# A change to a kernel

A Trainium2 kernel in Tile for eight cores. Each change is traced through the code before it is run; then its result is given, and at the end why.

## The inputs

From the reference program:

~~~python
kernel_name = 'mk_audio_tower_d1_tok_audfeat1024_r4_acee5c'
~~~

The reference program's inputs, by name, type and shape, before any split over the cores:

~~~text
x: bfloat16 [128, 125, 256]
L0_tok_Wv: bfloat16 [256, 256]
L0_tok_bv: bfloat16 [256]
L0_tok_Wo: bfloat16 [256, 256]
L0_tok_bo: bfloat16 [256]
L0_tok_decay_w: bfloat16 [32]
L0_attn_log_dt: bfloat16 [256]
L0_attn_log_A_real: bfloat16 [256, 32]
L0_attn_A_imag: bfloat16 [256, 32]
L0_attn_C: bfloat16 [256, 32, 2]
L0_attn_D: bfloat16 [256]
L0_ffn_rW1: bfloat16 [256, 1024]
L0_ffn_rb1: bfloat16 [1024]
L0_ffn_rW2: bfloat16 [1024, 1024]
L0_ffn_rb2: bfloat16 [1024]
L0_ffn_rW3: bfloat16 [1024, 8]
L0_ffn_rb3: bfloat16 [8]
L0_ffn_eW1: bfloat16 [8, 256, 1024]
L0_ffn_eb1: bfloat16 [8, 1024]
L0_ffn_eW2: bfloat16 [8, 1024, 256]
L0_ffn_eb2: bfloat16 [8, 256]
~~~

## The kernel

This version passes the check below.

~~~python
import math
from contextlib import ExitStack
import numpy as np
import concourse.bass as bass
from concourse import mybir
F32 = mybir.dt.float32
F16 = mybir.dt.float16
BF16 = mybir.dt.bfloat16
ALU = mybir.AluOpType
ACT = mybir.ActivationFunctionType
AX = mybir.AxisListType
T_IN = 125
T = 126
D = 256
NB = 16
E = 8
CAP = 19
H = 1024
GB = 4
NG = NB // GB
GT = GB * T
SL = E * CAP
MAGIC = 12582912.0
TWO_PI = 6.2831850
KSC = 512.0
def input_shard_spec():
    ax = ("core_a", "core_b", "hbm")
    return {
        "x": (ax, None, None),
        "L0_attn_log_dt": (ax,),
        "L0_attn_log_A_real": (ax, None),
        "L0_attn_A_imag": (ax, None),
        "L0_attn_C": (ax, None, None),
        "L0_attn_D": (ax,),
    }
def _consts():
    f = np.arange(T) + 0.5
    ang = 2 * np.pi * np.outer(np.arange(T), f) / (2 * T)
    fc, fs = np.cos(ang), -np.sin(ang)
    c16 = np.zeros((128, 2 * 128 + 4 * T), np.float16)
    c16[:, 0:128] = np.eye(128)
    c16[:T, 128:128 + T] = np.triu(np.ones((T, T)), 1)
    c16[:T, 256:] = np.concatenate([fc, fs, fc.T, fs.T], axis=1)
    cf = np.zeros((128, 32 + T), np.float32)
    cf[:, 0:19] = np.arange(CAP) - 1000.0
    cf[:, 19] = -0.5
    cf[:, 20] = math.pi / 2
    for q in range(4):
        cf[32 * q:32 * q + 32, 24 + q] = 1.0
    cf[:, 32:] = np.arange(T)
    sel = np.kron(np.eye(4), np.ones((1, 32)))
    return c16, cf, sel
def kernel(tc, ins, outs):
    nc = tc.nc
    out = outs[0]
    import ml_dtypes
    bf = ml_dtypes.bfloat16
    c16_np, cf_np, sel_np = _consts()
    c_f16 = nc.inline_tensor(c16_np, name="c_f16")
    c_bf = nc.inline_tensor(np.eye(128).astype(bf), name="c_bf")
    c_f = nc.inline_tensor(cf_np, name="c_f")
    c_s = nc.inline_tensor(sel_np.astype(bf), name="c_s")
    c_z = nc.inline_tensor(np.zeros((256,), bf), name="c_z")
    x = ins["x"]
    g_ = lambda k: ins["L0_" + k]
    V = nc.vector
    mult, add, sub = ALU.mult, ALU.add, ALU.subtract
    with (
        tc.sbuf_pool(name="cst", bufs=1) as cp,
        tc.sbuf_pool(name="wrk", bufs=2) as wp,
        tc.psum_pool(name="ps", bufs=1) as pp,
        tc.tile_pool(name="dr", bufs=1, space=bass.MemoryType.DRAM) as dp,
        ExitStack() as late_stack,
    ):
        ph_stack = ExitStack()
        ph = ph_stack.enter_context(tc.sbuf_pool(name="ph", bufs=1))
        def se_ps(shape, dt=F32, name="se"):
            return pp.tile(shape, dt, name=name, tag="se", bufs=4)
        def mm_ps(shape, dt=F32, name="mm"):
            return pp.tile(shape, dt, name=name, tag="mm", bufs=3)
        def tp_ps(shape, dt, name="tp"):
            return pp.tile(shape, dt, name=name, tag="tp", bufs=1)
        ld = nc.sync.dma_start
        la = ph.tile([128, 8], BF16, name="la")
        ai = ph.tile([128, 8], BF16, name="ai")
        cc_ = ph.tile([128, 8, 2], BF16, name="cc_")
        ldt = ph.tile([4, 8], BF16, name="ldt")
        sel = ph.tile([4, 128], BF16, name="sel")
        cfs = cp.tile([128, 32 + T], F32, name="cfs")
        wbuf = dp.tile([288], BF16, name="wbuf")
        wb = wbuf[:]
        w_in = g_("tok_decay_w")
        flat = lambda k, off, dims: bass.AP(g_(k), off, dims)
        zs = c_z[0:125]
        wo = ph.tile([128, 2, D], BF16, name="wo")
        wv = ph.tile([128, 2, D], BF16, name="wv")
        idb = cp.tile([128, 128], BF16, name="idb")
        wt = cp.tile([T_IN, T], BF16, name="wt")
        wtr = ph.tile([T_IN, T], BF16, name="wtr")
        x_sb = ph.tile([T_IN, NB, D], BF16, name="x_sb")
        c16 = cp.tile([128, 256 + 4 * T], F16, name="c16")
        idh = c16[:, 0:128]
        ustr = c16[:, 128:256]
        dft = [c16[:T, 256 + i * T:256 + (i + 1) * T] for i in range(4)]
        rows = ph.tile([1, 640], BF16, name="rows")
        bvc = ph.tile([128, 2], BF16, name="bvc")
        brow = ph.tile([96, 128], BF16, name="brow")
        nc.scalar.dma_start(ldt[:], flat("attn_log_dt", 0, [[1, 4], [4, 8]]))
        ld(sel[:], c_s[:, :])
        nc.scalar.dma_start(la[:], flat("attn_log_A_real", 0, [[1, 128], [128, 8]]))
        ld(cfs[:], c_f[:, :])
        nc.scalar.dma_start(ai[:], flat("attn_A_imag", 0, [[1, 128], [128, 8]]))
        ld(bass.AP(wb.tensor, wb.offset, [[157, 2], [1, 125]]), bass.AP(zs.tensor, 0, [[125, 2], [1, 125]]))
        ld(wbuf[125:157], w_in[:])
        ld(idb[:], c_bf[:, :])
        ld(wo[:], g_("tok_Wo")[:, :].rearrange("(a p) k -> p a k", p=128))
        ld(wv[:], g_("tok_Wv")[:, :].rearrange("(a p) d -> p a d", p=128))
        ld(x_sb[:, 0:GB], x[0:GB].rearrange("b t d -> t b d"))
        nc.scalar.dma_start(wtr[:], bass.AP(wb.tensor, wb.offset + 32, [[1, T_IN], [1, T]]))
        ld(cc_[:], flat("attn_C", 0, [[2, 128], [256, 8], [1, 2]]))
        ld(c16[:], c_f16[:, :])
        gl = nc.gpsimd.dma_start
        gl(bvc[:], g_("tok_bv")[:].rearrange("(a p) -> p a", p=128))
        gl(rows[:, 0:256], g_("tok_bo")[:].unsqueeze(0))
        gl(rows[:, 512:544], w_in[:].unsqueeze(0))
        gl(rows[:, 256:288], g_("attn_D")[:].unsqueeze(0))
        for g in range(1, NG):
            ld(x_sb[:, g * GB:(g + 1) * GB], x[g * GB:(g + 1) * GB].rearrange("b t d -> t b d"))
        ld(rows[:, 544:552], g_("ffn_rb3")[:].unsqueeze(0))
        ld(brow[0:8], g_("ffn_rb1")[:].rearrange("(m p) -> m p", p=128))
        ld(brow[8:16], g_("ffn_rb2")[:].rearrange("(m p) -> m p", p=128))
        ld(brow[16:80], g_("ffn_eb1")[:, :].rearrange("e (m p) -> (e m) p", p=128))
        ld(brow[80:96], g_("ffn_eb2")[:, :].rearrange("e (m p) -> (e m) p", p=128))
        rw1 = cp.tile([128, 2, H], BF16, name="rw1")
        ld(rw1[:], g_("ffn_rW1")[:, :].rearrange("(k p) h -> p k h", p=128))
        rw2 = cp.tile([128, 8, H], BF16, name="rw2")
        rw3 = cp.tile([128, 8, E], BF16, name="rw3")
        ew1 = cp.tile([128, E, 2, H], BF16, name="ew1")
        ew2 = cp.tile([128, E, 8, D], BF16, name="ew2")
        def load_big():
            V.tensor_copy(rw2[0:1, 0, 0:1], ksl[0:1, 0:1])
            for k in range(8):
                ld(rw2[:, k], g_("ffn_rW2")[k * 128:(k + 1) * 128, :])
            ld(rw3[:], g_("ffn_rW3")[:, :].rearrange("(k p) e -> p k e", p=128))
            for e in range(E):
                ld(ew1[:, e], g_("ffn_eW1")[e].rearrange("(k p) h -> p k h", p=128))
                ld(ew2[:, e], g_("ffn_eW2")[e].rearrange("(k p) d -> p k d", p=128))
        ones = cp.tile([1, 128], F16, name="ones")
        V.memset(ones[:], 1.0)
        G = nc.gpsimd
        dtp = se_ps([128, 8], name="dtp")
        nc.tensor.matmul(dtp[:], lhsT=sel[:], rhs=ldt[:], start=True, stop=True)
        sp = ph.tile([128, 28, 8], F32, name="sp")
        cnt = [0]
        def S():
            cnt[0] += 1
            return sp[:, cnt[0] - 1]
        dt, eA, na, b, th, tau = S(), S(), S(), S(), S(), S()
        nc.scalar.activation(dt, dtp[:], ACT.Exp)
        nc.scalar.activation(eA, la[:], ACT.Exp)
        V.tensor_tensor(na, eA, dt, mult)
        V.scalar_tensor_tensor(th, ai[:], 1.0 / (2 * math.pi), dt, mult, mult)
        BIG = [128, 8, T]
        lg_ = cfs[:, 32:32 + T].unsqueeze(1).to_broadcast(BIG)
        bt = lambda nm, d=F32: ph.tile(BIG, d, name=nm)
        th_b, na_b, rr = bt("th_b"), bt("na_b"), bt("rr")
        fr, ab = th_b, rr
        en, cs, sn = bt("en", F16), bt("cs", F16), bt("sn", F16)
        vr, vi = cs, sn
        G.tensor_tensor(na_b[:], na.unsqueeze(2).to_broadcast(BIG), lg_, mult)
        V.tensor_tensor(th_b[:], th.unsqueeze(2).to_broadcast(BIG), lg_, mult)
        nc.scalar.activation(tau, na, ACT.Tanh, scale=0.5)
        fr1, s1, sb_ = S(), S(), S()
        V.tensor_scalar(fr1, th, MAGIC, MAGIC, add, sub)
        V.tensor_scalar(rr[:], th_b[:], MAGIC, MAGIC, add, sub)
        V.tensor_tensor(fr1, th, fr1, sub)
        V.tensor_tensor(fr[:], th_b[:], rr[:], sub)
        woT = ph.tile([128, 2, D], BF16, name="woT")
        wtp = tp_ps([128, 2, D], BF16)
        for a in range(2):
            for k in range(2):
                nc.tensor.transpose(wtp[:, k, a * 128:(a + 1) * 128], wo[:, a, k * 128:(k + 1) * 128], idb[:])
        nc.scalar.copy(woT[:], wtp[:])
        nc.scalar.activation(en[:], na_b[:], ACT.Exp, scale=-1.0)
        V.scalar_tensor_tensor(ab[:], fr[:], -1.0, fr[:], mult, ALU.max)
        wr0 = wtr[:]
        V.tensor_copy(wt[:], bass.AP(wr0.tensor, wr0.offset + T - 1, [list(wr0.ap[0]), [-1, T]]))
        wcp = mm_ps([128, 2, D], name="wcp")
        for dch in range(2):
            for k in range(2):
                nc.tensor.matmul(
                    wcp[:, dch], lhsT=wv[:, k, dch * 128:(dch + 1) * 128], rhs=woT[:, k],
                    start=(k == 0), stop=(k == 1),
                )
        wct = ph.tile([128, 2, D], F16, name="wct")
        bcp = mm_ps([1, D], name="bcp")
        for k in range(2):
            nc.tensor.matmul(bcp[:], lhsT=bvc[:, k:k + 1], rhs=woT[:, k], start=(k == 0), stop=(k == 1))
        nc.scalar.activation(sn[:], fr[:], ACT.Sin, scale=TWO_PI)
        nc.scalar.activation(s1, fr1, ACT.Sin, scale=TWO_PI / 2)
        nc.scalar.activation(sb_, fr1, ACT.Sin, scale=TWO_PI)
        nc.scalar.activation(cs[:], ab[:], ACT.Sin, scale=-TWO_PI, bias=cfs[:, 20:21])
        nc.scalar.copy(wct[:], wcp[:])
        em, ee, zr, zi, t1, t2, t3, t4, den = S(), S(), S(), S(), S(), S(), S(), S(), S()
        cr, ci, wr_, wi_, CR, CI = S(), S(), S(), S(), S(), S()
        V.tensor_scalar(t1, tau, 1.0, None, add)
        V.reciprocal(t1, t1)
        V.scalar_tensor_tensor(em, tau, -2.0, t1, mult, mult)
        V.tensor_scalar(ee, em, 1.0, None, add)
        V.tensor_tensor(den, eA, eA, mult)
        V.tensor_tensor(t3, ai[:], ai[:], mult)
        V.tensor_tensor(den, den, t3, add)
        V.reciprocal(den, den)
        V.tensor_scalar(den, den, 2.0 * KSC, None, mult)
        V.tensor_tensor(cr, cc_[:, :, 0], den, mult)
        V.tensor_tensor(ci, cc_[:, :, 1], den, mult)
        V.tensor_tensor(t2, s1, s1, mult)
        V.tensor_tensor(t2, t2, ee, mult)
        V.scalar_tensor_tensor(zr, t2, -2.0, em, mult, add)
        V.tensor_tensor(zi, ee, sb_, mult)
        V.tensor_tensor(t1, zi, ai[:], mult)
        V.tensor_tensor(t2, zr, eA, mult)
        V.tensor_tensor(wr_, t1, t2, sub)
        V.tensor_tensor(t3, zi, eA, mult)
        V.tensor_tensor(t4, zr, ai[:], mult)
        V.scalar_tensor_tensor(wi_, t3, -1.0, t4, mult, sub)
        V.tensor_tensor(t1, cr, wr_, mult)
        V.tensor_tensor(t2, ci, wi_, mult)
        V.tensor_tensor(CR, t1, t2, sub)
        V.tensor_tensor(t3, cr, wi_, mult)
        V.tensor_tensor(t4, ci, wr_, mult)
        V.scalar_tensor_tensor(CI, t3, -1.0, t4, mult, sub)
        crb = ph.tile([128, 8, 4], F16, name="crb")
        cib = ph.tile([128, 8, 4], F16, name="cib")
        mq = cfs[:, 24:28].unsqueeze(1).to_broadcast([128, 8, 4])
        V.tensor_tensor(crb[:], CR.unsqueeze(2).to_broadcast([128, 8, 4]), mq, mult)
        V.tensor_tensor(cib[:], CI.unsqueeze(2).to_broadcast([128, 8, 4]), mq, mult)
        sw = ph.tile([1, 1], F32, name="sw")
        V.tensor_reduce(sw[:], rows[:, 512:544], AX.X, add)
        bc = ph.tile([1, D], F16, name="bc")
        V.scalar_tensor_tensor(bc[:], bcp[:], sw[:], rows[:, 0:256], mult, add)
        V.tensor_tensor(vi[:], en[:], sn[:], mult)
        V.tensor_tensor(vr[:], en[:], cs[:], mult)
        ksl = ph.tile([T, 64], F16, name="ksl")
        ksa = ph.tile([T, 8, 64], F16, name="ksa")
        ks = ph.tile([T, 2, D], F16, name="ks")
        def k_spectrum():
            ktp = mm_ps([T, 32], name="ktp")
            for hh in range(8):
                o = ktp[:, 4 * hh:4 * hh + 4]
                nc.tensor.matmul(o, lhsT=vr[:, hh], rhs=crb[:, hh], start=True, stop=False)
                nc.tensor.matmul(o, lhsT=vi[:, hh], rhs=cib[:, hh], start=False, stop=True)
            kts = ph.tile([T, 32], F16, name="kts")
            V.tensor_scalar(kts[:], ktp[:], 1.0 / KSC, None, mult)
            V.scalar_tensor_tensor(kts[0:1], ktp[0:1], 1.0 / KSC, rows[:, 256:288], mult, add)
            khp = mm_ps([T, 2, 32], name="khp")
            for c in range(2):
                nc.tensor.matmul(khp[:, c], lhsT=dft[c], rhs=kts[:], start=True, stop=True)
            V.tensor_scalar(ksl[:], khp[:].rearrange("p c h -> p (c h)"), 1.0 / T, None, mult)
            with tc.collective(replica_groups=[list(range(8))], shared_outs=[ksa[:]], sems=1) as cc:
                cc.remote_dma_broadcast_einops(ksa[:], ksl[:], remote_sem=cc.sems[0], repeat="R p f -> S p R f")
                cc.wait_inc(cc.sems[0], 16, acquire=[ksa[:]])
        def ks_merge():
            V.tensor_copy(ks[:].rearrange("p c (r h) -> p c r h", r=8), ksa[:].rearrange("p r (c h) -> p c r h", c=2))
        bia = cp.tile([128, 96], F32, name="bia")
        nb1 = cp.tile([128, E, 8], F32, name="nb1")
        b1h = cp.tile([128, E, 8], F16, name="b1h")
        rb3 = cp.tile([1, GB, E], F16, name="rb3")
        def biases():
            btp = tp_ps([128, 96], BF16)
            nc.tensor.transpose(btp[:], brow[:], idb[:96, :96])
            nc.scalar.copy(bia[:], btp[:])
            G.tensor_scalar(nb1[:].rearrange("p e m -> p (e m)"), bia[:, 16:80], -1.0, None, mult)
            G.tensor_copy(b1h[:].rearrange("p e m -> p (e m)"), bia[:, 16:80])
            G.tensor_copy(rb3[:], rows[:, 544:552].unsqueeze(1).to_broadcast([1, GB, E]))
        h_sb = cp.tile([T, NB, D], F32, name="h_sb")
        usa = ph.tile([T, 8, 2, 2, D], F16, name="usa")
        ev = [0]
        def evac_relu(dst, src, bias):
            ev[0] += 1
            if ev[0] % 2:
                nc.scalar.activation(dst, src, ACT.Relu, bias=bias)
            else:
                nc.vector.tensor_scalar(dst, src, bias, 0.0, ALU.add, ALU.max)
        def evac_copy(dst, src):
            ev[0] += 1
            if ev[0] % 2:
                nc.scalar.copy(dst, src)
            else:
                nc.vector.tensor_copy(dst, src)
        def ln(src, norm_src, dst, nm):
            st = wp.tile([T, 2, 6], F32, name="st" + nm)
            mv = wp.tile([T, 2, 2], F32, name="mv" + nm)
            rs = wp.tile([T, 2], F32, name="rs" + nm)
            for i in range(2):
                V.bn_stats(st[:, i], src[:, i])
                V.bn_aggr(mv[:, i], st[:, i])
            G.tensor_scalar(rs[:], mv[:, :, 1], 1e-5, None, add)
            G.tensor_tensor(rs[:], rs[:], cfs[:T, 19:20].to_broadcast([T, 2]), ALU.pow)
            for i in range(2):
                V.tensor_scalar(dst[:, i], norm_src[:, i], mv[:, i, 0:1], rs[:, i:i + 1], sub, mult)
        ztok = {}
        zTs = {}
        lt = None
        def a1(c):
            sT = wp.tile([128, 2, 2, T], F16, name="sT")
            sps = se_ps([128, 2, 2, T], name="sps")
            for k in range(2):
                for i in range(2):
                    nc.tensor.matmul(sps[:, k, i], lhsT=x_sb[:, 2 * c + i, k * 128:(k + 1) * 128], rhs=wt[:], start=True, stop=True)
            nc.scalar.copy(sT[:], sps[:])
            return sT
        def a2(c, sT):
            hp = se_ps([T, 2, D], name="hp")
            for i in range(2):
                nc.tensor.matmul(hp[:, i], lhsT=ones[:, :T], rhs=bc[:], start=True, stop=False)
                for k in range(2):
                    nc.tensor.matmul(hp[:, i], lhsT=sT[:, k, i], rhs=wct[:, k], start=False, stop=(k == 1))
            hs = h_sb[:, 2 * c:2 * c + 2]
            nc.scalar.copy(hs, hp[:])
            u = wp.tile([T, 2, D], F16, name="u")
            ln(hp, hs, u, "a")
            return u
        def a3(c, u):
            for q in range(2):
                up = mm_ps([T, 2, D], name="up")
                nc.tensor.matmul(up[:], lhsT=dft[q], rhs=u[:], start=True, stop=True)
                if q:
                    V.tensor_copy(usa[:, c, q], up[:])
                else:
                    nc.scalar.copy(usa[:, c, q], up[:])
        def b1(c):
            us_ = usa[:, c].rearrange("p a b d -> p (a b) d")
            pa = ph.tile([T, 2, 2, D], F16, name="pa", bufs=2)
            pb = ph.tile([T, 2, 2, D], F16, name="pb", bufs=2)
            V.tensor_tensor(pa[:].rearrange("p a b d -> p (a b) d"), us_, ks[:, 0].unsqueeze(1).to_broadcast([T, 4, D]), mult)
            V.tensor_tensor(pb[:].rearrange("p a b d -> p (a b) d"), us_, ks[:, 1].unsqueeze(1).to_broadcast([T, 4, D]), mult)
            yr = ph.tile([T, 2, D], F16, name="yr", bufs=2)
            yi = ph.tile([T, 2, D], F16, name="yi", bufs=2)
            G.tensor_tensor(yi[:], pa[:, 1], pb[:, 0], add)
            V.tensor_tensor(yr[:], pa[:, 0], pb[:, 1], sub)
            return yr, yi
        def b2(c, y):
            g = c // 2
            if c % 2 == 0:
                ztok[g] = wp.tile([T, GB, D], F16, name="zt", bufs=4)
                zTs[g] = wp.tile([128, 2, GT], F16, name="zT", bufs=3)
            yp = se_ps([T, 2, D], name="yp")
            nc.tensor.matmul(yp[:], lhsT=dft[2], rhs=y[0][:], start=True, stop=False)
            nc.tensor.matmul(yp[:], lhsT=dft[3], rhs=y[1][:], start=False, stop=True)
            hs = h_sb[:, 2 * c:2 * c + 2]
            V.tensor_tensor(hs, yp[:], hs, add)
            o = 2 * (c % 2)
            ln(hs, hs, ztok[g][:, o:o + 2], "b")
        def b3(c):
            g = c // 2
            zt, zT = ztok[g], zTs[g]
            o = 2 * (c % 2)
            tp = tp_ps([128, 2, 2, T], F16)
            for k in range(2):
                for i in range(2):
                    nc.tensor.transpose(tp[:, k, i], zt[:, o + i, k * 128:(k + 1) * 128], idh[:T, :T])
            nc.scalar.copy(zT[:, :, o * T:(o + 2) * T], tp[:].rearrange("p k b t -> p k (b t)"))
        def gen_b(cs_):
            ys = {}
            n = len(cs_)
            for j in range(n + 2):
                if 0 <= j - 2 < n:
                    b3(cs_[j - 2])
                    yield
                if j < n:
                    ys[j] = b1(cs_[j])
                    yield
                if 0 <= j - 1 < n:
                    b2(cs_[j - 1], ys[j - 1])
                    yield
        h2s = {}
        def gen_r(g):
            zT = zTs[g]
            h1 = wp.tile([128, 8, GT], F16, name="h1", bufs=1)
            for m in range(8):
                ps = mm_ps([128, GT], name="l1")
                for k in range(2):
                    nc.tensor.matmul(ps[:], lhsT=rw1[:, k, m * 128:(m + 1) * 128], rhs=zT[:, k], start=(k == 0), stop=(k == 1))
                evac_relu(h1[:, m], ps[:], bia[:, m:m + 1])
                yield
            h2 = wp.tile([128, 8, GT], F16, name="h2", bufs=1)
            h2s[g] = h2
            for m in range(8):
                ps = mm_ps([128, GT], name="l2")
                for k in range(8):
                    nc.tensor.matmul(ps[:], lhsT=rw2[:, k, m * 128:(m + 1) * 128], rhs=h1[:, k], start=(k == 0), stop=(k == 7))
                    if k in (1, 3, 5):
                        yield
                if g < 2:
                    nc.scalar.activation(h2[:, m], ps[:], ACT.Relu, bias=bia[:, 8 + m:9 + m])
                else:
                    evac_relu(h2[:, m], ps[:], bia[:, 8 + m:9 + m])
                yield
        rt = {}
        def gen_post(g):
            h2 = h2s[g]
            lp = tp_ps([T, GB, E], F32, name="lp")
            nc.tensor.matmul(lp[:], lhsT=ones[:, :T], rhs=rb3[:], start=True, stop=False, skip_group_check=True)
            for i in range(GB):
                for k in range(8):
                    nc.tensor.matmul(lp[:, i], lhsT=h2[:, k, i * T:(i + 1) * T], rhs=rw3[:, k], start=False, stop=(k == 7), skip_group_check=True)
            lg = wp.tile([T, GB, E], F32, name="lg")
            V.tensor_copy(lg[:], lp[:])
            m8 = wp.tile([T, GB, 8], F32, name="m8")
            for i in range(GB):
                V.max(m8[:, i], lg[:, i])
            mask = wp.tile([T, GB, E], F16, name="mask")
            V.tensor_tensor(mask[:], lg[:], m8[:, :, 1:2].to_broadcast([T, GB, E]), ALU.is_ge)
            V.tensor_tensor(lg[:], lg[:], m8[:, :, 0:1].to_broadcast([T, GB, E]), ALU.subtract)
            ex = wp.tile([T, GB, E], F32, name="ex")
            nc.scalar.activation(ex[:], lg[:], ACT.Exp)
            yield
            pp_ = tp_ps([T, GB, E], F32, name="pos")
            nc.tensor.matmul(pp_[:], lhsT=ustr[:T, :T], rhs=mask[:], start=True, stop=True)
            sm = wp.tile([T, GB], F32, name="smx")
            V.tensor_reduce(sm[:], ex[:], AX.X, ALU.add)
            V.reciprocal(sm[:], sm[:])
            gate = wp.tile([T, GB, E], F16, name="gate")
            V.tensor_tensor(gate[:], ex[:], sm[:].unsqueeze(2).to_broadcast([T, GB, E]), ALU.mult)
            pm = wp.tile([T, GB, E], F32, name="pm")
            V.scalar_tensor_tensor(pm[:], mask[:], -1000.0, pp_[:], ALU.mult, ALU.add)
            P = wp.tile([T, GB, E, CAP], F16, name="P")
            Gt = wp.tile([T, GB, E, CAP], F16, name="G")
            pmb = pm[:].rearrange("p b e -> p (b e)").unsqueeze(2).to_broadcast([T, GB * E, CAP])
            gtb = gate[:].rearrange("p b e -> p (b e)").unsqueeze(2).to_broadcast([T, GB * E, CAP])
            V.tensor_tensor(P[:].rearrange("p b e s -> p (b e) s"), pmb, cfs[:T, 0:19].unsqueeze(1).to_broadcast([T, GB * E, CAP]), ALU.is_equal)
            G.tensor_tensor(Gt[:].rearrange("p b e s -> p (b e) s"), P[:].rearrange("p b e s -> p (b e) s"), gtb, ALU.mult)
            rt[g] = (P, Gt)
            yield
        xds, gts, eos = {}, {}, {}
        def gen_head(g):
            P, Gt = rt[g]
            xd = xds[g] = lt.tile([128, 2, E, GB, CAP], F16, name="xd")
            zt = ztok[g]
            for c in range(2):
                for k in range(2):
                    dpp = se_ps([128, 2, E, CAP], name="dpp")
                    for i in range(2):
                        b = 2 * c + i
                        nc.tensor.matmul(dpp[:, i], lhsT=zt[:, b, k * 128:(k + 1) * 128], rhs=P[:, b].rearrange("p e s -> p (e s)"), start=True, stop=True)
                    evac_copy(xd[:, k, :, 2 * c:2 * c + 2, :], dpp[:].rearrange("p b e s -> p e b s"))
                    yield
            GTt = gts[g] = lt.tile([76, GB, 2, T], F16, name="GT")
            gp = tp_ps([76, GB, 2, T], F16)
            for i in range(GB):
                for hf in range(2):
                    nc.tensor.transpose(gp[:, i, hf], Gt[:, i, 4 * hf:4 * hf + 4].rearrange("p e s -> p (e s)"), idh[:T, :T])
            evac_copy(GTt[:], gp[:])
            yield
        NSL = GB * CAP
        def gen_e(g):
            xd = xds[g]
            eo = eos[g] = lt.tile([128, 2, GB, E, CAP], F16, name="eo")
            hids = {}
            def l1(e, mh):
                if mh == 0:
                    hids[e] = lt.tile([128, 8, NSL], F16, name="hid", bufs=3)
                hid = hids[e]
                hps = mm_ps([128, 4, NSL], name="hps")
                for m4 in range(4):
                    m = mh * 4 + m4
                    for k in range(2):
                        nc.tensor.matmul(hps[:, m4], lhsT=ew1[:, e, k, m * 128:(m + 1) * 128], rhs=xd[:, k, e].rearrange("p b s -> p (b s)"), start=(k == 0), stop=(k == 1))
                if mh == 0:
                    V.tensor_tensor(hid[:, 0:4], hps[:], nb1[:, e, 0:4].unsqueeze(2).to_broadcast([128, 4, NSL]), ALU.max)
                else:
                    for m4 in range(4):
                        m = 4 + m4
                        nc.scalar.activation(hid[:, m], hps[:, m4], ACT.Relu, bias=bia[:, 16 + e * 8 + m:17 + e * 8 + m])
            def l2(e, dch):
                hid = hids[e]
                eps_ = se_ps([128, GB, CAP], name="eps")
                for k in range(8):
                    nc.tensor.matmul(eps_[:].rearrange("p b s -> p (b s)"), lhsT=ew2[:, e, k, dch * 128:(dch + 1) * 128], rhs=hid[:, k], start=(k == 0), stop=(k == 7))
                V.tensor_scalar(eo[:, dch, :, e], eps_[:], ec[:, e, dch:dch + 1], None, ALU.add)
            l1(0, 0)
            yield
            l1(0, 1)
            yield
            for e in range(E):
                for q in range(2):
                    if e + 1 < E:
                        l1(e + 1, q)
                        yield
                for q in range(2):
                    l2(e, q)
                    yield
        def gen_tail(g):
            eo, GTt = eos[g], gts[g]
            for c in range(2):
                et = tp_ps([76, 2, 2, 2, 128], F16)
                es = lt.tile([76, 2, 2, 2, 128], F16, name="es")
                for i in range(2):
                    for hf in range(2):
                        for dch in range(2):
                            nc.tensor.transpose(et[:, i, hf, dch], eo[:, dch, 2 * c + i, 4 * hf:4 * hf + 4].rearrange("p e s -> p (e s)"), idh[:])
                nc.scalar.copy(es[:, 0], et[:, 0])
                V.tensor_copy(es[:, 1], et[:, 1])
                yield
                op = se_ps([T, 2, D], name="op")
                for i in range(2):
                    for hf in range(2):
                        nc.tensor.matmul(op[:, i], lhsT=GTt[:, 2 * c + i, hf], rhs=es[:, i, hf].rearrange("p a d -> p (a d)"), start=(hf == 0), stop=(hf == 1))
                b0 = g * GB + 2 * c
                og = lt.tile([T, 2, D], BF16, name="og")
                V.tensor_tensor(og[:], op[:], h_sb[:, b0:b0 + 2], add)
                every = lt.tile([T, 8, 2 * D], BF16, name="every")
                with tc.collective(replica_groups=[list(range(8))], shared_outs=[every[:]], sems=1) as cc:
                    cc.remote_dma_broadcast_einops(
                        every[:], og[:].rearrange("p b d -> p (b d)"), remote_sem=cc.sems[0], repeat="R p f -> S p R f"
                    )
                    cc.wait_inc(cc.sems[0], 16, acquire=[every[:]])
                for r in range(8):
                    nc.sync.dma_start(
                        out[r * NB + b0:r * NB + b0 + 2].rearrange("b t d -> t b d"),
                        every[:, r].rearrange("p (b d) -> p b d", b=2),
                    )
                yield
        ec = cp.tile([128, E, 2], F32, name="ec")
        def gen_init_e():
            ecp = se_ps([128, E, 2], name="ecp")
            for e in range(E):
                for dch in range(2):
                    for k in range(4):
                        nc.tensor.matmul(ecp[:, e, dch:dch + 1], lhsT=ew2[:, e, k, dch * 128:(dch + 1) * 128], rhs=b1h[:, e, k:k + 1], start=(k == 0), stop=(k == 3))
            V.tensor_tensor(ec[:].rearrange("p e d -> p (e d)"), ecp[:].rearrange("p e d -> p (e d)"), bia[:, 80:96], add)
            yield
        def gen_swap():
            nonlocal lt
            ph_stack.close()
            lt = late_stack.enter_context(tc.sbuf_pool(name="late", bufs=2, reuse_waits="tile"))
            yield
        def seq(*fs):
            for f in fs:
                yield from f()
        def weave(main, bg, every, first=0):
            for n, _ in enumerate(main):
                if bg is not None and n >= first and (n - first) % every == 0:
                    next(bg, None)
        def drain(bg):
            for _ in bg:
                pass
        sT_, u_ = {}, {}
        for j in range(8 + 3):
            if j < 8:
                sT_[j] = a1(j)
            if j == 1:
                k_spectrum()
                load_big()
            if 0 <= j - 3 < 8:
                a3(j - 3, u_.pop(j - 3))
            if 0 <= j - 1 < 8:
                u_[j - 1] = a2(j - 1, sT_.pop(j - 1))
            if j == 6:
                biases()
            if j == 8:
                ks_merge()
        bb = gen_b(list(range(8)))
        for _ in range(3 * 2 + 1):
            next(bb)
        weave(gen_r(0), bb, 4, 2)
        b_rest = bb
        bb = seq(lambda: b_rest, lambda: gen_post(0), gen_init_e, gen_swap, lambda: gen_head(0))
        weave(gen_r(1), bb, 2)
        drain(bb)
        bb = gen_post(1)
        weave(gen_e(0), bb, 8, 2)
        drain(bb)
        bb = seq(lambda: gen_tail(0), lambda: gen_head(1))
        weave(gen_r(2), bb, 4, 2)
        drain(bb)
        bb = gen_post(2)
        weave(gen_e(1), bb, 8, 2)
        drain(bb)
        bb = seq(lambda: gen_tail(1), lambda: gen_head(2))
        weave(gen_r(3), bb, 4, 2)
        drain(bb)
        bb = seq(lambda: gen_post(3), lambda: gen_head(3))
        weave(gen_e(2), bb, 4, 2)
        drain(bb)
        bb = gen_tail(2)
        weave(gen_e(3), bb, 4, 2)
        drain(bb)
        drain(gen_tail(3))
~~~

## The check

Each version is built for the chip and then run in the instruction-level simulator with its race detector on. The run must end, and the outputs must be finite and agree with the reference within bounds. A version can fail by a data race, a semaphore race, a deadlock, NaN or inf, wrong values, a read of memory that it has not written, or a refusal by the build. The simulator fills memory that was never written with NaN and refuses most reads of bytes that still belong to an earlier tile. Tile gives a tile its slot at its first write; tiles of one tag take their slots in the order in which the code first writes them, while other ready work may be reordered; a deadlock over slots is found when the kernel is built.

## Change 1, to the kernel above

~~~diff
--- before.py
+++ after.py
@@ -546,45 +546,47 @@
         def drain(bg):
             for _ in bg:
                 pass
-        sT_, u_ = {}, {}
-        for j in range(8 + 3):
-            if j < 8:
-                sT_[j] = a1(j)
-            if j == 1:
-                k_spectrum()
-                load_big()
-            if 0 <= j - 3 < 8:
-                a3(j - 3, u_.pop(j - 3))
-            if 0 <= j - 1 < 8:
-                u_[j - 1] = a2(j - 1, sT_.pop(j - 1))
-            if j == 6:
-                biases()
-            if j == 8:
-                ks_merge()
-        bb = gen_b(list(range(8)))
-        for _ in range(3 * 2 + 1):
-            next(bb)
-        weave(gen_r(0), bb, 4, 2)
-        b_rest = bb
-        bb = seq(lambda: b_rest, lambda: gen_post(0), gen_init_e, gen_swap, lambda: gen_head(0))
-        weave(gen_r(1), bb, 2)
-        drain(bb)
-        bb = gen_post(1)
-        weave(gen_e(0), bb, 8, 2)
-        drain(bb)
-        bb = seq(lambda: gen_tail(0), lambda: gen_head(1))
-        weave(gen_r(2), bb, 4, 2)
-        drain(bb)
-        bb = gen_post(2)
-        weave(gen_e(1), bb, 8, 2)
-        drain(bb)
-        bb = seq(lambda: gen_tail(1), lambda: gen_head(2))
-        weave(gen_r(3), bb, 4, 2)
-        drain(bb)
-        bb = seq(lambda: gen_post(3), lambda: gen_head(3))
-        weave(gen_e(2), bb, 4, 2)
-        drain(bb)
-        bb = gen_tail(2)
-        weave(gen_e(3), bb, 4, 2)
-        drain(bb)
-        drain(gen_tail(3))
+        ET = mybir.EngineType
+        with tc.manual_schedule(engines={ET.PE, ET.Activation, ET.DVE, ET.Pool}):
+            sT_, u_ = {}, {}
+            for j in range(8 + 3):
+                if j < 8:
+                    sT_[j] = a1(j)
+                if j == 1:
+                    k_spectrum()
+                    load_big()
+                if 0 <= j - 3 < 8:
+                    a3(j - 3, u_.pop(j - 3))
+                if 0 <= j - 1 < 8:
+                    u_[j - 1] = a2(j - 1, sT_.pop(j - 1))
+                if j == 6:
+                    biases()
+                if j == 8:
+                    ks_merge()
+            bb = gen_b(list(range(8)))
+            for _ in range(3 * 2 + 1):
+                next(bb)
+            weave(gen_r(0), bb, 4, 2)
+            b_rest = bb
+            bb = seq(lambda: b_rest, lambda: gen_post(0), gen_init_e, gen_swap, lambda: gen_head(0))
+            weave(gen_r(1), bb, 2)
+            drain(bb)
+            bb = gen_post(1)
+            weave(gen_e(0), bb, 8, 2)
+            drain(bb)
+            bb = seq(lambda: gen_tail(0), lambda: gen_head(1))
+            weave(gen_r(2), bb, 4, 2)
+            drain(bb)
+            bb = gen_post(2)
+            weave(gen_e(1), bb, 8, 2)
+            drain(bb)
+            bb = seq(lambda: gen_tail(1), lambda: gen_head(2))
+            weave(gen_r(3), bb, 4, 2)
+            drain(bb)
+            bb = seq(lambda: gen_post(3), lambda: gen_head(3))
+            weave(gen_e(2), bb, 4, 2)
+            drain(bb)
+            bb = gen_tail(2)
+            weave(gen_e(3), bb, 4, 2)
+            drain(bb)
+            drain(gen_tail(3))
~~~

### Trace

1. The diff is one hunk. It adds `ET = mybir.EngineType` and wraps the whole closing driver, from `sT_, u_ = {}, {}` to `drain(gen_tail(3))`, in `tc.manual_schedule(engines={ET.PE, ET.Activation, ET.DVE, ET.Pool})`. Its loops, indices, weave periods, shapes, tags and `bufs` are the same text as before, indented. The DMA issuer (sync) is not in the set. What may alter is the order in which the four compute engines take their instructions; the set-up code above the block stays outside.

2. What does the name do? Its body is not printed. The plain reading is that each listed engine runs its instructions in the order in which the code emits them, with no priority reordering. The Trainium skill describes the engines as separate instruction streams synchronised by semaphores, so an instruction waiting at the head of such a stream holds everything behind it there. On that reading the question is: does any tile's first write stand, in emission order, before the last reader of the tile whose slot it needs? Formerly ready work could move past such a write; now it cannot on these engines. Each tag taken up below is checked for that.

3. Prologue, tag `sT` (2 slots). At trip j, `a1(j)` writes sT j, then `a2(j-1)` reads sT j-1. At j=2, sT 2 needs sT 0, which was read at trip 1. At j=7, sT 7 needs sT 5, read at trip 6. At j=8 to 10 no sT is made. Tag `u` (2 slots): at trip j `a3(j-3)` reads u j-3 before `a2(j-1)` writes u j-1, and those two share a slot. At j=3, u 0 is read and then u 2 is written into its place. The order of those two lines closes it.

4. PSUM tags `se` and `mm` (4 and 3 slots). `sps`, `hp`, `up`, `yp`, `dpp`, `eps`, `op` and `ecp` are evacuated in the same function call that fills them. In `gen_r` an `l2` tile stays open across `if k in (1, 3, 5): yield`, but the background pieces there (`gen_b`, `gen_post`, `gen_init_e`, `gen_head`, `gen_tail`) take only `se` and `tp`. No `mm` tile is opened inside an open one, so these cycles do not arise from `mm` or `se` alone.

5. The collective in `k_spectrum` at j=1: a core sends `ksl` and waits for `ksa`. The inputs of the send are emitted earlier, and every core runs the same text. The engine carrying the wait is not visible, but the wait needs only sends that each core emits ahead of it. It can cost time and shows no cycle.

6. Background `gen_b`: number its 24 yields. 1 b1(0), 2 b1(1), 3 b2(0), 4 b3(0), 5 b1(2), 6 b2(1), 7 b3(1), 8 b1(3), and so on to 16 b3(4), 17 b1(6), 18 b2(5), 19 b3(5), 20 b1(7), 21 b2(6), 22 b3(6), 23 b2(7), 24 b3(7). Seven are taken by `for _ in range(3 * 2 + 1)`. `gen_r` yields 8 + 8*4 = 40 times, so `weave(gen_r(0), bb, 4, 2)` steps at n=2,6,...,38, ten times. 17 are then done.

7. Tag `zT` (3 slots): zT 3 is first written by b3(6), number 22, inside the weave of `gen_r(1)`. It needs zT 0, read only by layer one of `gen_r(0)`, which has been emitted in full. That is in order. `yr`, `yi`, `pa`, `pb` (2 slots): b1(j+1) follows b2(j-1) in the list, so these hold too.

8. Tag `h2` has `bufs=1`. `gen_r(1)` writes h2 of group 1; who last reads h2 of group 0? `gen_post(0)`, through `nc.tensor.matmul(lp[:, i], lhsT=h2[:, k, ...])`. The weave `weave(gen_r(1), bb, 2)` steps at n=0,2,4,... The steps give: n=0 b2(5), n=2 b3(5), n=4 b1(7), n=6 b2(6), n=8 b3(6), n=10 b2(7), n=12 b3(7), n=14 first part of `gen_post(0)`.

9. On the main side of that weave, n=0 to 7 are the eight layer-one trips. For m=0 of layer two, n=8, 9, 10 are the yields at k=1, 3, 5. After k=7 comes `nc.scalar.activation(h2[:, m], ps[:], ACT.Relu, ...)`, since g=1 is below 2, and then the yield n=11. So ACT's first write of h2 1 is emitted before n=11, and the readers of h2 0 are emitted at n=14. With one slot, that ACT instruction must wait for PE's `lp` matmuls.

10. Could PE reach `lp` anyway, while ACT stands still? Between them PE has b3(7)'s four transposes (n=12) and the first six matmuls of m=1. The m=1 tile is the next `mm` tile after m=0, and three slots hold m=0, m=1 and one already evacuated, so `mm` does not stop PE there. The transposes can run once b3(6)'s `tp` copy, emitted at n=8 before the stuck write, is done.

11. `lp` itself is `tp_ps([T, GB, E], F32, name="lp")`, tag `tp`, `bufs=1`. It needs b3(7)'s tile released, and its reader is `nc.scalar.copy(zT[:, :, o * T:(o + 2) * T], tp[:]...)`, an ACT instruction emitted at n=12, behind the ACT write of n=11. The cycle is: ACT write of h2 1 waits for PE `lp` matmuls; `lp` waits for the `tp` slot; the slot waits for ACT's copy; that copy stands behind the ACT write. Nothing outside the four engines breaks it. In the free schedule the copy could pass the blocked write, which is how the unwrapped text ran.

12. Remaining places. h1 (1 slot): group g+1 writes after all of group g's layer two, in order. h2 2 and h2 3: `gen_post(1)` and `gen_post(2)` are drained in `gen_e` before `gen_r(2)` and `gen_r(3)`, so only group 0 to 1 is out of order. `gen_swap` closes `ph` after `b_rest` has ended, and no later piece names a `ph` tile. No arithmetic, shape or operand changes, so a value fault has no source.

13. Forecast: the fixed order makes a certain slot cycle between ACT and PE over `h2` and `tp`, met at `gen_r(1)` m=0. It should be found while the build allocates slots, before any simulation. The remaining doubt is whether `manual_schedule` really fixes emission order, which rests on its name.

Verdict before the run: it deadlocks (chance of passing: 7 in 100).

### Result

The version deadlocked.

~~~text
concourse.bass_interp.DeadlockException: Deadlock detected!
Tile h2_938 (needed by I-969, InstActivation from kernel.py::396) is waiting for a slot of tag 'h2' (without tag= or offset=, a tile's tag is its name) of pool 'wrk' (bufs=1); all of that tag's slots are held by h2_704.
Tile lp_983 (needed by I-984, InstMatmult from kernel.py::404) is waiting for a slot of tag 'tp' of pool 'ps' (bufs=1); all of that tag's slots are held by tp_973.
If the tiles on a line above must be live at the same time, raise bufs= for their tag or give some of them another tag.
Core 0, ins I-978, InstTensorCopy from kernel.py::363 deadlocked waiting for instruction I-969, InstActivation from kernel.py::396 to start in instruction I-978
Core 0, ins I-985, InstMatmult from kernel.py::407 deadlocked waiting for instruction I-984, InstMatmult from kernel.py::404 to start in instruction I-985
Core 0, ins I-986, InstMatmult from kernel.py::407 deadlocked waiting for instruction I-984, InstMatmult from kernel.py::404 to start in instruction I-986
Core 0, ins I-986, InstMatmult from kernel.py::407 deadlocked waiting for instruction I-985, InstMatmult from kernel.py::407 to start in instruction I-986
Core 0, ins I-987, InstMatmult from kernel.py::407 deadlocked waiting for instruction I-986, InstMatmult from kernel.py::407 to start in instruction I-987
Core 0, ins I-989, InstMatmult from kernel.py::407 deadlocked waiting for instruction I-984, InstMatmult from kernels/tile
~~~

## Trying a fix

Steps 8 to 11 found it: `h2_938` (I-969, bufs=1) waits for `h2_704`, and `lp_983` (I-984) waits for `tp_973`. The repair must emit `gen_post(0)` before that `h2` write. Placing it ahead of `b_rest` does so without another slot.

~~~diff
--- before.py
+++ after.py
@@ -569,5 +569,5 @@
             weave(gen_r(0), bb, 4, 2)
             b_rest = bb
-            bb = seq(lambda: b_rest, lambda: gen_post(0), gen_init_e, gen_swap, lambda: gen_head(0))
+            bb = seq(lambda: gen_post(0), lambda: b_rest, gen_init_e, gen_swap, lambda: gen_head(0))
             weave(gen_r(1), bb, 2)
             drain(bb)
~~~

The `lp` matmuls now come at n=0, after all of `gen_r(0)` and before the first write of the second `h2`. `gen_post(0)` needs nothing from the later `gen_b` pieces, and those still end before `gen_swap`. Space and arithmetic are unchanged. The `tp`, `zT`, `P`, `hid` and late-pool slots are also released in emission order. The risk left is a fault around the collectives or pool swap under fixed order. Chance of passing: 88 in 100.

The patched version passed the check.

The pass confirms that the earlier place for `gen_post(0)` removes the cycle with all four engines still in the set and one slot each for `h2` and `tp`; the patched version was not run on a chip. The patch cures the fault and drops no part of the change. `b_rest` now follows both parts of `gen_post(0)`, so b3(7) moves from n=12 to n=16. The try's "must" is too strict: as the message suggests, a second slot for `h2`, if SBUF has room for it, would also let that write go ahead.

## Why change 1 failed

The deciding rule is that an engine held to emission order must not meet a write to a reused slot before the old tile's last reader, if that reader depends on a later instruction of the same engine. The order comes from `manual_schedule`; its body is not printed, and the message's "to start" edges bear the reading out. Before the change, free ordering of ACT protected the same weave and slots.

On a chip. The build stops while the instructions are being ordered, so no program exists and nothing reaches a chip.

The trace in hindsight. The forecast was right, and steps 8 to 11 decided it. The run of the patched version agrees with step 12 as well: once group 0's readers of `h2` come ahead of group 1's first write, no second fault shows.

Step 2 was a reading of a name, as step 13 admits; the message's edges support it. Step 5 speaks of "The engine carrying the wait", but there is none: by default `cc.wait_inc` only declares that the semaphore will gain a count, and this core's later accesses to `ksa` wait for it. Nothing in the verdict rests on that.

To carry over. When a change pins an engine to emission order, check every reused slot in the woven code, whatever the tag's `bufs`: a write on that engine emitted before the last reader of the tile whose slot it takes is a deadlock if that reader depends, through a slot or through data, on a later instruction of the pinned engine.
